# A change to a kernel

A Trainium2 kernel in raw Bass. Each change is traced through the code before it is run; then its result is given, and at the end why.

## The inputs

From the reference program:

~~~python
kernel_name = 'mk_pixart_seq_d2_seqx_r4_bc50b8'
~~~

The reference program's inputs, by name, type and shape:

~~~text
x: float32 [16, 128, 256]
cond_1024: float32 [16, 256]
ctx_1024: float32 [16, 128, 256]
L0_xcond_w_ada: float32 [256, 2304]
L0_xcond_b_ada: float32 [2304]
L0_xcond_w_qkv: float32 [256, 768]
L0_xcond_b_qkv: float32 [768]
L0_xcond_w_so: float32 [256, 256]
L0_xcond_b_so: float32 [256]
L0_xcond_w_q: float32 [256, 256]
L0_xcond_b_q: float32 [256]
L0_xcond_w_kv: float32 [256, 512]
L0_xcond_b_kv: float32 [512]
L0_xcond_w_co: float32 [256, 256]
L0_xcond_b_co: float32 [256]
L0_xcond_w_m1: float32 [256, 2048]
L0_xcond_b_m1: float32 [2048]
L0_xcond_w_m2: float32 [1024, 256]
L0_xcond_b_m2: float32 [256]
L1_xcond_Wq: float32 [256, 256]
L1_xcond_bq: float32 [256]
L1_xcond_Wkv: float32 [256, 512]
L1_xcond_bkv: float32 [512]
L1_xcond_Wp: float32 [256, 256]
L1_xcond_bp: float32 [256]
L1_xcond_Wss_q: float32 [256, 512]
L1_xcond_bss_q: float32 [512]
L1_xcond_Wss_kv: float32 [256, 512]
L1_xcond_bss_kv: float32 [512]
~~~

## The kernel

This version passes the check below. Parts that the changes do not touch are left out, as marked.

~~~python
from contextlib import ExitStack
import concourse.bass as bass
from concourse import mybir
F32 = mybir.dt.float32
ALU = mybir.AluOpType
ACT = mybir.ActivationFunctionType
AX = mybir.AxisListType
P = 128
B = 16
C = 256
CK = C // P
H = 16
D = C // H
HC = P // D
HID = 1024
HB = HID // P
SLOTS = 4
ITERS = B // SLOTS
QH = 4
PHASES = 3 * SLOTS
UNITS = PHASES * (H // QH)
RING = 6
FILLS = PHASES // RING
GONE = -(2.0 ** 127)
SELF, CROSS, LAST, MLP, CTX = range(5)
LNS = {SELF: 1e-6, CROSS: 1e-6, MLP: 1e-6, LAST: 1e-5, CTX: 1e-5}
NMOD = 4 * len(LNS)
NBIAS = 18 + 4 + 4 + 4 + 2 + 2 + 2 + 2 + 16
SCORE_AHEAD, TURN_LAG, SUM_LAG, O_LAG = 1, 3, 4, 5
SCORE_BANKS, TURN_BANKS, DENSE_BANKS = 3, 2, 2
EARLY, ON_TIME, LATE = range(3)
def dve_order(part):
    if part[0] in ("norm", "glu"):
        return EARLY
    return LATE if part[0] == "kv" or part[0] == "q" and part[1] != LAST else ON_TIME
PLAN, AHEAD = {}, {}
def _put(step, *part):
    if step < 0:
        AHEAD.setdefault(step + UNITS, []).append(part)
    else:
        PLAN.setdefault(step, []).append(part)
# ... lines 42 to 56 left out
STEPS = range(-SCORE_AHEAD, max(max(PLAN), UNITS + O_LAG - 1) + 1)
DENSE_USES = {"q": 1, "kv": 1, "turn": 1, "turn_ctx": 1, "out": 1, "up": 2}
NTH, COUNT = {}, {}
# ... lines 60 to 70 left out
DENSE, DENSE_FIRST, N_DENSE, N_FIRST = {}, {}, 0, 0
# ... lines 72 to 85 left out
GATE = {SELF: 0, CROSS: 1, MLP: 2}
N_OUT = COUNT["out"]
WEIGHTS = {("out", SELF): ("so",), ("kv", CROSS): ("kv",), ("q", CROSS): ("q",), ("out", CROSS): ("co",),
           ("up", 0): ("m1",), ("out", MLP): ("m2",), ("kv", LAST): ("lkv",), ("q", LAST): ("lq",),
           ("out", LAST): ("lp",)}
SCALED = {("q", CROSS): 2, ("q", LAST): 3}
KV_ORDER = [part[1:] for part in sorted((q for q in NTH if q[0] == "kv"), key=NTH.get)]
QUERY_BIAS = {SELF: 26, CROSS: 30, LAST: 34}
KEY_BIAS = {SELF: 28, CROSS: 32, LAST: 36}
def block_kernel(nc, a, out):
    with ExitStack() as ctx:
        def sb(name, *shape):
            return ctx.enter_context(nc.sbuf_tensor(name, list(shape), F32))
        def bank(name):
            return ctx.enter_context(nc.psum_tensor(name, [P, 512], F32))
        def sem(name):
            return ctx.enter_context(nc.semaphore(name))
# ... lines 103 to 111 left out
        l_p = sb("l_p", P, CK, C)
        w_query = {SELF: w_qkv[:, :, 0:C], CROSS: w_q[:], LAST: l_q[:]}
        w_key = {SELF: w_qkv[:, :, C:2 * C], CROSS: w_kv[:, :, 0:C], LAST: l_kv[:, :, 0:C]}
        w_value = {SELF: w_qkv[:, :, 2 * C:3 * C], CROSS: w_kv[:, :, C:2 * C], LAST: l_kv[:, :, C:2 * C]}
        w_out = {SELF: w_so, CROSS: w_co, LAST: l_p}
        b_value = sb("b_value", P, 3, C)
        b_out = sb("b_out", P, 4, C)
# ... lines 119 to 128 left out
        ctx_in = sb("ctx_in", P, SLOTS, C)
        gates = sb("gates", P, SLOTS, 3 * C)
        x_mid = sb("x_mid", P, SLOTS, C)
        x_skip = sb("x_skip", P, SLOTS, C)
        gated = sb("gated", P, C)
        x_norm = sb("x_norm", P, 3, C)
        ln_stats = sb("ln_stats", P, 4, 6)
        ln_mv = sb("ln_mv", P, 4, 2)
        ln_var = sb("ln_var", P, 4, 1)
        ln_rstd = sb("ln_rstd", P, 4, 1)
        h_t = sb("h_t", P, SLOTS, CK, P)
        ctx_t = sb("ctx_t", P, 1, CK, P)
        ctx_norm_t = sb("ctx_norm_t", P, 3, CK, P)
        q_t = sb("q_t", P, RING, CK, P)
        k_t = sb("k_t", P, 3, CK, P)
        k_blocks = sb("k_blocks", P, RING, CK, HC, P)
        v_pad = sb("v_pad", P, RING, H // 2, 2, 32)
        neg_max = sb("neg_max", P, 4, QH)
        probs = sb("probs", P, 4, QH, P)
        left = sb("left", P, 4, QH, P)
        top8 = sb("top8", P, 2, QH, 8)
        probs_t = sb("probs_t", P, 3, QH, P)
        inv_sum = sb("inv_sum", P, CK, P)
        o_t = sb("o_t", P, CK, P)
        lin_a = sb("lin_a", P, 2, 4, P)
        tanh_a = sb("tanh_a", P, 2, 4, P)
        half_b = sb("half_b", P, 2, 4, P)
        glu = sb("glu", P, HB, P)
        gate_rows = glu[0:B].rearrange("p j t -> p (j t)")[:, 0:3 * C]
        gates_dram = nc.dram_tensor("gates_dram", (B, 3 * C), F32).ap()
        FIRST = 2
        arena = k_blocks[:, FIRST:].rearrange("p r c h t -> p (r c h t)")
        NADA = 9 * C
        w_ada = arena[:, 0:CK * NADA].rearrange("p (c n) -> p c n", c=CK)
        ss_q = arena[:, CK * NADA:CK * (NADA + 2 * C)].rearrange("p (c n) -> p c n", c=CK)
        ss_kv = arena[:, CK * (NADA + 2 * C):CK * (NADA + 4 * C)].rearrange("p (c n) -> p c n", c=CK)
        spare = arena[0:B, CK * (NADA + 4 * C):]
# ... lines 166 to 169 left out
        o_bank = bank("o_bank")
        dense_bank = [bank(f"dense_bank{n}") for n in range(DENSE_BANKS)]
        o_view = o_bank[:].rearrange("p (c k t) -> p c k t", c=CK, k=2)
        cond_loaded = sem("cond_loaded")
        ada_loaded = [sem(f"ada_loaded{k}") for k in range(3)]
# ... lines 175 to 207 left out
        v_ready = sem("v_ready")
        skip_part = sem("skip_part")
        skip_ready = sem("skip_ready")
        gated_done = sem("gated_done")
        x_done = sem("x_done")
        lin_a_done = sem("lin_a_done")
        tanh_done = sem("tanh_done")
        half_b_done = sem("half_b_done")
        silu_done = sem("silu_done")
        glu_done = sem("glu_done")
        dense_ready = sem("dense_ready")
        dense_free = [sem(f"dense_free{n}") for n in range(DENSE_BANKS)]
        scores_ready = sem("scores_ready")
        topk_step = sem("topk_step")
        scored = sem("scored")
        left_ready = sem("left_ready")
        probs_ready = sem("probs_ready")
        mask_done = sem("mask_done")
        top_ready = sem("top_ready")
        turned = sem("turned")
        probs_t_ready = sem("probs_t_ready")
        o_ready = sem("o_ready")
        inv_done = sem("inv_done")
        o_t_ready = sem("o_t_ready")
        block = ctx.enter_context(nc.Block())
        def phase_of(kind, s):
            return SLOTS * kind + s
        @block.sync
        def _(sp):
            def chunks(w):
                return w.rearrange("(c p) n -> p c n", p=P)
            def rows(v):
                return v.rearrange("(c p) -> c p", p=P)
            sp.dma_start(cond, a["cond_1024"]).then_inc(cond_loaded, 16)
            at = 0
            for v in (a["L0_xcond_b_ada"], a["L1_xcond_bss_q"], a["L1_xcond_bss_kv"],
                      a["L0_xcond_b_qkv"][0:2 * C], a["L0_xcond_b_q"], a["L0_xcond_b_kv"][0:C],
# ... lines 245 to 263 left out
            def place_k(part, i):
                r = phase_of(*part[1:]) % RING
                sp.wait_ge(k_ready, i * COUNT["kv"] + NTH[part] + 1)
                for h in range(HC):
                    rows_h = slice(D * h, D * h + D)
                    sp.dma_start(k_blocks[rows_h, r, :, h, :], k_t[rows_h, NTH[part] % 3]).then_inc(k_placed[r], 16)
            for s in range(FIRST, SLOTS):
                sp.dma_start(x_in[:, s, :], a["x"][s]).then_inc(x_loaded[s], 16)
            for s in range(SLOTS):
                sp.dma_start(ctx_in[:, s, :], a["ctx_1024"][s]).then_inc(ctx_loaded[s], 16)
            for key, dst, src in (("kv", w_kv, "L0_xcond_w_kv"), ("so", w_so, "L0_xcond_w_so"),
                                  ("q", w_q, "L0_xcond_w_q"), ("lq", l_q, "L1_xcond_Wq")):
                sp.dma_start(dst[:], chunks(a[src])).then_inc(w_loaded[key], 16)
            sp.wait_ge(blocks_zeroed, 1)
            for t in sorted(AHEAD):
# ... lines 279 to 281 left out
            for n, v in enumerate((a["L0_xcond_b_so"], a["L0_xcond_b_co"], a["L1_xcond_bp"],
                                   a["L0_xcond_b_m2"])):
                sp.dma_start(b_out[:, n, :], v.partition_broadcast(P)).then_inc(b_out_loaded, 16)
            for key, dst, src in (("lkv", l_kv, "L1_xcond_Wkv"),
                                  ("m1", w_m1, "L0_xcond_w_m1"), ("co", w_co, "L0_xcond_w_co"),
                                  ("m2", w_m2, "L0_xcond_w_m2"), ("lp", l_p, "L1_xcond_Wp")):
                sp.dma_start(dst[:], chunks(a[src])).then_inc(w_loaded[key], 16)
            sp.wait_ge(setup_dve, 9)
            sp.dma_start(gates_dram, gate_rows).then_inc(gates_stored, 16)
# ... lines 291 to 295 left out
            def body(i, more):
                for t in STEPS:
                    for part in PLAN.get(t, ()):
                        name, kind, s = part
                        nxt = (i + 1) * SLOTS + s
                        if name == "kv":
                            place_k(part, i)
                            if kind == CROSS and more:
                                sp.dma_start(ctx_in[:, s, :], a["ctx_1024"][nxt]).then_inc(ctx_loaded[s], 16)
                        if name == "out":
                            if kind == LAST or more:
                                sp.wait_ge(x_done, i * N_OUT + NTH[part] + 1)
                                sp.sem_inc(sp_passed, 1)
                            if kind == LAST:
                                sp.dma_start(out[i * SLOTS + s], x_mid[:, s, :]).then_inc(y_stored, 16)
                            if kind == SELF and more:
                                sp.dma_start(x_in[:, s, :], a["x"][nxt]).then_inc(x_loaded[s], 16)
                            if kind == MLP and more:
                                sp.dma_start(gates[:, s, :], gates_dram[nxt].partition_broadcast(P)).then_inc(gates_loaded[s], 16)
                    for part in AHEAD.get(t, ()) if more else ():
                        if part[0] == "kv":
                            place_k(part, i + 1)
                sp.wait_ge(y_stored, (i + 1) * 16 * SLOTS)
                sp.sem_inc(y_gone, 1)
            with sp.Fori(0, ITERS - 1) as i:
                body(i, True)
            body(ITERS - 1, False)
        @block.gpsimd
        def _(pool):
            nc.gpsimd.memset(ident[:], 0.0).then_inc(ident_step, 1)
            pool.wait_ge(ident_step, 1)
            nc.gpsimd.affine_select(out=ident[:], in_=ident[:], compare_op=ALU.not_equal, fill=1.0,
                                    base=0, pattern=[[-1, P]], channel_multiplier=1).then_inc(consts_ready, 1)
            nc.gpsimd.memset(minus_half[:], -0.5)
            nc.gpsimd.memset(v_pad[:], 0.0)
            nc.gpsimd.memset(one_cols[:], 0.0).then_inc(ident_step, 1)
            pool.wait_ge(ident_step, 2)
            nc.gpsimd.memset(one_cols[:, 0, 0:D], 1.0)
            nc.gpsimd.memset(one_cols[:, 1, D:2 * D], 1.0).then_inc(consts_ready, 1)
            nc.gpsimd.memset(k_blocks[:, 0:FIRST], 0.0).then_inc(blocks_zeroed, 1)
            def scale_query(kind):
                key, w = {SELF: "qkv", CROSS: "q", LAST: "lq"}[kind], w_query[kind]
                pool.wait_ge(w_loaded[key], 16)
                nc.gpsimd.tensor_scalar(w, w, 0.25, 1.0, ALU.mult, ALU.mult).then_inc(w_scaled, 1)
            pool.wait_ge(consts_ready, 2)
            scale_query(SELF)
            def dense_part(part, i, base, round_, n_dense):
                name, kind, s = part
                n = NTH[part]
                if name == "stats":
                    pool.wait_ge(stats_done, i * COUNT["stats"] + n + 1)
                    pool.sem_inc(pool_passed, 1)
                    nc.gpsimd.tensor_scalar(ln_var[:, n % 4], ln_mv[:, n % 4, 1:2], LNS[kind], 1.0,
                                            ALU.add, ALU.mult).then_inc(var_done, 1)
                    pool.wait_ge(var_done, i * COUNT["stats"] + n + 1)
                    nc.gpsimd.tensor_tensor(ln_rstd[:, n % 4], ln_var[:, n % 4], minus_half[:],
                                            ALU.pow).then_inc(rstd_done, 1)
                if name == "skip":
                    x_old = x_in if kind == SELF else x_mid
                    if kind == SELF:
                        pool.wait_ge(x_loaded[s], (i + 1) * 16)
                        pool.wait_ge(gates_loaded[s], (i + 1) * 16)
                    else:
                        before = {CROSS: SELF, MLP: CROSS, LAST: MLP}[kind]
                        pool.wait_ge(x_done, i * N_OUT + NTH["out", before, s] + 1)
                    bias = b_out[:, {SELF: 0, CROSS: 1, LAST: 2, MLP: 3}[kind], :]
                    if s == 0:
                        pool.wait_ge(b_out_loaded, 4 * 16)
                    if kind in GATE:
                        g = gates[:, s, GATE[kind] * C:(GATE[kind] + 1) * C]
                        nc.gpsimd.tensor_tensor(x_skip[:, s, :], bias, g, ALU.mult).then_inc(skip_part, 1)
                        m = n - sum(1 for q in PLAN_SKIPS_LAST if q < n)
                        pool.wait_ge(skip_part, i * (COUNT["skip"] - SLOTS) + m + 1)
                        bias = x_skip[:, s, :]
                    nc.gpsimd.tensor_tensor(x_skip[:, s, :], x_old[:, s, :], bias,
                                            ALU.add).then_inc(skip_ready, 1)
                if name == "glu":
                    pool.wait_ge(silu_done, i * COUNT["glu"] + n + 1)
                    pool.wait_ge(half_b_done, i * COUNT["glu"] + n + 1)
                    nc.gpsimd.tensor_tensor(glu[:, 4 * kind:4 * kind + 4], tanh_a[:, n % 2],
                                            half_b[:, n % 2], ALU.mult).then_inc(glu_done, 1)
            def dense_parts(i, t, more, early):
                for part in PLAN.get(t, ()):
                    if (part[0] in ("stats", "glu")) == early:
                        dense_part(part, i, i * N_DENSE, i * (N_DENSE // DENSE_BANKS),
                                   (DENSE if more else DENSE_LAST)[part])
                for part in AHEAD.get(t, ()) if more else ():
                    if (part[0] in ("stats", "glu")) == early:
                        dense_part(part, i + 1, i * N_DENSE, i * (N_DENSE // DENSE_BANKS), DENSE[part])
            def body(i, more):
                for t in STEPS:
                    dense_parts(i, t, more, True)
                    if 0 <= t < UNITS and SLOTS * 4 <= t < 2 * SLOTS * 4:
                        n = t - SLOTS * 4
                        pool.wait_ge(left_ready, i * 4 * SLOTS + n + 1)
                        pool.sem_inc(pool_passed, 1)
                        nc.gpsimd.tensor_scalar(left[:, t % 4], left[:, t % 4], GONE, None,
                                                ALU.is_equal).then_inc(mask_done, 1)
                        pool.wait_ge(mask_done, i * 4 * SLOTS + n + 1)
                        pool.wait_ge(probs_ready, i * UNITS + t + 1)
                        nc.gpsimd.tensor_tensor(left[:, t % 4], left[:, t % 4], probs[:, t % 4],
                                                ALU.mult).then_inc(top_ready, 1)
                    dense_parts(i, t, more, False)
            for t in sorted(AHEAD):
                for part in AHEAD[t]:
                    dense_part(part, 0, 0, 0, DENSE_FIRST[part])
            scale_query(CROSS)
            pool.wait_ge(setup_dve, 9)
            nc.gpsimd.memset(k_blocks[:, FIRST:FIRST + 2], 0.0).then_inc(blocks_zeroed, 1)
            scale_query(LAST)
            with pool.Fori(0, ITERS - 1) as i:
                body(i, True)
            body(ITERS - 1, False)
        @block.scalar
        def _(act):
            act.wait_ge(cond_loaded, 16)
            nc.scalar.activation(cond_tanh, cond, ACT.Tanh, scale=0.5).then_inc(setup_act, 1)
            def dense_part(part, i, base, round_, n_dense):
                name, kind, s = part
                n = n_dense
                if name in ("turn", "turn_ctx"):
# ... lines 417 to 421 left out
                    d = dense_bank[n % DENSE_BANKS]
                    dst, at = (h_t[:, s], 0) if name == "turn" else (ctx_norm_t[:, s % 3], 2 * P)
                    if name == "turn_ctx":
                        nc.scalar.copy(ctx_t[:, 0].rearrange("p c t -> p (c t)"), d[:, 0:2 * P])
                    ln = {SELF: 0, CROSS: 1, MLP: 2, LAST: 3, CTX: 4}[kind]
                    for c in range(CK):
                        e = nc.scalar.activation(dst[:, c], d[:, at + P * c:at + P * c + P], ACT.Identity,
                                                 scale=mod_now[:, s, 4 * ln + c:4 * ln + c + 1],
                                                 bias=mod_now[:, s, 4 * ln + 2 + c:4 * ln + 3 + c])
                        if c == 0:
                            e.then_inc(h_ready, 1)
# ... lines 433 to 435 left out
                if name == "up":
# ... lines 437 to 441 left out
                    for j in range(4):
                        col = 46 + 4 * kind + j
                        e = nc.scalar.activation(half_b[:, m % 2, j], dense_bank[(n + 1) % DENSE_BANKS][:, P * j:P * j + P],
                                                 ACT.Identity, scale=0.5, bias=bias_cols[:, col:col + 1])
                    e.then_inc(half_b_done, 1)
                    act.wait_ge(half_b_done, i * COUNT["up"] + m + 1)
                    act.sem_inc(dense_free[(n + 1) % DENSE_BANKS], 1)
            def dense_parts(i, t, more):
                for part in PLAN.get(t, ()):
                    dense_part(part, i, i * N_DENSE, i * (N_DENSE // DENSE_BANKS),
                               (DENSE if more else DENSE_LAST)[part])
                for part in AHEAD.get(t, ()) if more else ():
                    dense_part(part, i + 1, i * N_DENSE, i * (N_DENSE // DENSE_BANKS), DENSE[part])
            def body(i, more):
                for t in STEPS:
                    u = t - TURN_LAG
                    if 0 <= u < UNITS:
                        act.wait_ge(turned, i * UNITS + u + 1)
                        nc.scalar.copy(probs_t[:, u % 3].rearrange("p h t -> p (h t)"),
                                       turn_bank[u % TURN_BANKS][:]).then_inc(probs_t_ready, 1)
                    if 0 <= t < UNITS:
                        act.wait_ge(scored, i * UNITS + t + 1)
                        for h in range(QH):
                            e = nc.scalar.activation(probs[:, t % 4, h], score_bank[t % SCORE_BANKS][:, P * h:P * h + P],
                                                     ACT.Exp, bias=neg_max[:, t % 4, h:h + 1])
                        e.then_inc(probs_ready, 1)
                    dense_parts(i, t, more)
            for t in sorted(AHEAD):
                for part in AHEAD[t]:
                    dense_part(part, 0, 0, 0, DENSE_FIRST[part])
            act.wait_ge(consts_ready, 2)
            act.wait_ge(setup_dve, 9)
            zero = one_cols[:, 0, D:D + 1]
            for r in range(FIRST + 2, RING):
                nc.scalar.copy(k_blocks[:, r].rearrange("p c h t -> p (c h t)"),
                               zero.broadcast_to([P, CK * HC * P])).then_inc(blocks_zeroed, 1)
            with act.Fori(0, ITERS - 1) as i:
                body(i, True)
            body(ITERS - 1, False)
        @block.vector
        def _(dve):
            dve.wait_ge(setup_act, 1)
            nc.vector.scalar_tensor_tensor(out=cond_silu, in0=cond_tanh, scalar=1.0, in1=cond,
                                           op0=ALU.add, op1=ALU.mult).then_inc(setup_dve, 1)
            dve.wait_ge(setup_dve, 1)
            nc.vector.tensor_scalar(cond_silu, cond_silu, 0.5, None, ALU.mult).then_inc(setup_dve, 1)
            dve.wait_ge(setup_pe, 1)
            nc.vector.tensor_copy(bias_cols[:], dense_bank[0][:, 0:NBIAS]).then_inc(setup_dve, 1)
# ... lines 490 to 497 left out
            nc.vector.tensor_copy(to_ss[:, :, 2:4], ss[:, :, 2:4])
            for kind in (SELF, CROSS, LAST):
                q = bias_cols[:, QUERY_BIAS[kind]:QUERY_BIAS[kind] + CK]
                nc.vector.tensor_scalar(q, q, 0.25, None, ALU.mult)
            nc.vector.tensor_scalar(bias_cols[:, 46:46 + HB], bias_cols[:, 46:46 + HB], 0.5, None,
                                    ALU.mult).then_inc(setup_dve, 1)
            dve.wait_ge(setup_pe, 2)
            nc.vector.tensor_copy(silu_t[:].rearrange("p c b -> p (c b)"),
# ... lines 506 to 509 left out
            mod_psum = score_bank[0][:, 0:NMOD * B].rearrange("p (j b) -> p j b", b=B)
            nc.vector.tensor_tensor(to_mod[:, 0:4], mod_psum[:, 0:4], mod_bias[:, 0:4].unsqueeze(2).broadcast_to([P, 4, B]),
                                    ALU.add).then_inc(setup_dve, 1)
            dve.wait_ge(setup_dve, 6)
# ... lines 514 to 516 left out
            def top_k(i, u):
                n = u - 4 * SLOTS
                bank_u, l = score_bank[u % SCORE_BANKS], left[:, u % 4]
                base = (i * 4 * SLOTS + n) * 4
                for h in range(QH):
                    e = nc.vector.max(top8[:, 0, h], bank_u[:, P * h:P * h + P])
                e.then_inc(topk_step, 1)
                dve.wait_ge(topk_step, base + 1)
                nc.vector.tensor_scalar(neg_max[:, u % 4].unsqueeze(2), top8[:, 0, :, 0:1], -1.0, None,
                                        ALU.mult)
                for h in range(QH):
                    e = nc.vector.match_replace(l[:, h], top8[:, 0, h], bank_u[:, P * h:P * h + P], GONE)
                e.then_inc(topk_step, 1)
                dve.wait_ge(topk_step, base + 2)
                dve.sem_inc(scored, 1)
                for h in range(QH):
                    e = nc.vector.max(top8[:, 1, h], l[:, h])
                e.then_inc(topk_step, 1)
# ... lines 535 to 541 left out
            def dense_part(part, i, base, round_, n_dense):
# ... lines 543 to 545 left out
                if name == "stats":
# ... lines 547 to 553 left out
                    else:
                        before = {CROSS: SELF, MLP: CROSS, LAST: MLP}[kind]
                        dve.wait_ge(x_done, i * N_OUT + NTH["out", before, s] + 1)
                    nc.vector.bn_stats(ln_stats[:, m % 4], src).then_inc(bn_done, 1)
                    dve.wait_ge(bn_done, i * COUNT["stats"] + m + 1)
                    dve.sem_inc(dve_passed, 1)
                    nc.vector.bn_aggr(ln_mv[:, m % 4], ln_stats[:, m % 4]).then_inc(stats_done, 1)
                if name == "norm":
# ... lines 562 to 564 left out
                    nc.vector.tensor_scalar(x_norm[:, m % 3], src, ln_mv[:, g, 0:1], ln_rstd[:, g, 0:1],
                                            ALU.subtract, ALU.mult).then_inc(norm_done, 1)
                if name == "q":
                    r = phase_of(kind, s) % RING
                    b = bias_cols[:, QUERY_BIAS[kind]:QUERY_BIAS[kind] + CK]
                    dve.wait_ge(dense_ready, base + n + 1)
                    nc.vector.tensor_tensor(q_t[:, r], d[:, 0:C].rearrange("p (c t) -> p c t", t=P),
                                            b.unsqueeze(2).broadcast_to([P, CK, P]), ALU.add).then_inc(q_ready, 1)
                    dve.wait_ge(q_ready, i * COUNT["q"] + m + 1)
                    dve.sem_inc(dense_free[n % DENSE_BANKS], 1)
                if name == "kv":
# ... lines 576 to 581 left out
                    nc.vector.tensor_tensor(k_t[:, m % 3], d[:, 0:C].rearrange("p (c t) -> p c t", t=P),
                                            b.unsqueeze(2).broadcast_to([P, CK, P]), ALU.add).then_inc(k_ready, 1)
                    v = v_pad[:, r].rearrange("p g a j -> p (g a j)").rearrange("p (g w) -> p g w", w=64)
                    for odd in range(2):
                        src = d[:, C:2 * C].rearrange("p (g a j) -> p g a j", a=2, j=D)[:, :, odd]
                        bv = b_value[:, kind].rearrange("p (g a j) -> p g a j", a=2, j=D)[:, :, odd]
                        e = nc.vector.tensor_tensor(v[:, :, 48 * odd:48 * odd + D], src, bv, ALU.add)
                    e.then_inc(v_ready, 1)
                    dve.wait_ge(v_ready, i * COUNT["kv"] + m + 1)
                    dve.sem_inc(dense_free[n % DENSE_BANKS], 1)
                if name == "out":
                    dve.wait_ge(dense_ready, base + n + 1)
                    skip = i * COUNT["skip"] + NTH["skip", kind, s] + 1
                    if kind == LAST:
# ... lines 596 to 599 left out
                        dve.sem_inc(dense_free[n % DENSE_BANKS], 1)
                    else:
                        g = gates[:, s, GATE[kind] * C:(GATE[kind] + 1) * C]
                        dve.wait_ge(gates_loaded[s], (i + 1) * 16)
                        nc.vector.tensor_tensor(gated[:], d[:, 0:C], g, ALU.mult).then_inc(dense_free[n % DENSE_BANKS], 1)
                        dve.wait_ge(dense_free[n % DENSE_BANKS], round_ + n // DENSE_BANKS + 2)
                        dve.wait_ge(skip_ready, skip)
# ... lines 607 to 610 left out
                if name == "up":
                    dve.wait_ge(dense_ready, base + n + 1)
                    b = bias_cols[:, 38 + 4 * kind:42 + 4 * kind]
                    nc.vector.tensor_tensor(lin_a[:, m % 2], d[:].rearrange("p (j t) -> p j t", t=P),
                                            b.unsqueeze(2).broadcast_to([P, 4, P]), ALU.add).then_inc(lin_a_done, 1)
                    dve.wait_ge(lin_a_done, i * COUNT["up"] + m + 1)
                    dve.sem_inc(dense_free[n % DENSE_BANKS], 1)
                if name == "glu":
                    dve.wait_ge(tanh_done, i * COUNT["glu"] + m + 1)
                    nc.vector.scalar_tensor_tensor(
                        out=tanh_a[:, m % 2].rearrange("p j t -> p (j t)"),
                        in0=tanh_a[:, m % 2].rearrange("p j t -> p (j t)"), scalar=1.0,
                        in1=lin_a[:, m % 2].rearrange("p j t -> p (j t)"),
                        op0=ALU.add, op1=ALU.mult).then_inc(silu_done, 1)
            def dense_parts(i, t, more, when):
                for part in PLAN.get(t, ()):
                    if dve_order(part) == when:
                        dense_part(part, i, i * N_DENSE, i * (N_DENSE // DENSE_BANKS),
                                   (DENSE if more else DENSE_LAST)[part])
                for part in AHEAD.get(t, ()) if more else ():
                    if dve_order(part) == when:
                        dense_part(part, i + 1, i * N_DENSE, i * (N_DENSE // DENSE_BANKS), DENSE[part])
            def body(i, more):
                for t in STEPS:
                    dense_parts(i, t, more, EARLY)
                    u = t - O_LAG
                    if 0 <= u < UNITS and u % 4 == 3:
                        ph = u // 4
                        dve.wait_ge(o_ready, i * PHASES + ph + 1)
                        nc.vector.reciprocal(inv_sum[:], o_view[:, :, 1]).then_inc(inv_done, 1)
                        dve.wait_ge(inv_done, i * PHASES + ph + 1)
                        nc.vector.tensor_tensor(o_t[:], o_view[:, :, 0], inv_sum[:], ALU.mult).then_inc(o_t_ready, 1)
                    if 0 <= t < UNITS:
                        dve.wait_ge(scores_ready, i * UNITS + t + 1)
                        dve.sem_inc(dve_passed, 1)
                        if t // (4 * SLOTS) == CROSS:
                            top_k(i, t)
                        else:
                            nc.vector.tensor_reduce(neg_max[:, t % 4], score_bank[t % SCORE_BANKS][:].rearrange("p (h t) -> p h t", t=P),
                                                    AX.X, ALU.max, negate=True).then_inc(scored, 1)
                    dense_parts(i, t - 1, more, LATE)
                    dense_parts(i, t, more, ON_TIME)
            for t in sorted(AHEAD):
                for part in AHEAD[t]:
                    dense_part(part, 0, 0, 0, DENSE_FIRST[part])
            dve.wait_ge(setup_pe, 4)
            nc.vector.tensor_tensor(to_mod[:, 4:], mod_psum[:, 4:], mod_bias[:, 4:].unsqueeze(2).broadcast_to([P, NMOD - 4, B]),
                                    ALU.add).then_inc(setup_dve, 1)
            dve.wait_ge(gate_bias_loaded, 16)
            dve.wait_ge(setup_pe, 5)
            nc.vector.tensor_tensor(gate_rows[:, 0:2 * C], score_bank[1][0:B, :], gate_bias[:, 0:2 * C],
                                    ALU.add).then_inc(setup_dve, 1)
            nc.vector.tensor_tensor(gate_rows[:, 2 * C:3 * C], score_bank[2][0:B, 0:C], gate_bias[:, 2 * C:3 * C],
                                    ALU.add).then_inc(setup_dve, 1)
            dve.wait_ge(setup_dve, 9)
            with dve.Fori(0, ITERS - 1) as i:
                body(i, True)
            body(ITERS - 1, False)
        @block.tensor
        def _(pe):
            pe.wait_ge(consts_ready, 1)
            pe.wait_ge(rows_loaded, 9 * 16)
            nc.tensor.transpose(dense_bank[0][:, 0:NBIAS], bias_rows[:], ident[0:NBIAS, 0:NBIAS]).then_inc(setup_pe, 1)
            pe.wait_ge(setup_dve, 2)
            for c in range(CK):
                e = nc.tensor.transpose(dense_bank[1][:, B * c:B * c + B], cond_silu[:, P * c:P * c + P], ident[0:B, 0:B])
            e.then_inc(setup_pe, 1)
            pe.wait_ge(setup_dve, 5)
            def modulate(first, w):
                for j, block_w in enumerate(w, first):
                    for c in range(CK):
                        e = nc.tensor.matmul(score_bank[0][:, B * j:B * j + B], block_w[:, c], silu_t[:, c],
                                             start=(c == 0), stop=(c == CK - 1))
                return e
            def ada_blocks(k):
                return [w_ada[:, :, C * m + P * c:C * m + P * c + P] for m in (3 * k + 1, 3 * k) for c in range(CK)]
# ... lines 687 to 690 left out
            def dense_part(part, i, base, round_, n_dense):
# ... lines 692 to 701 left out
                if name == "turn":
                    pe.wait_ge(norm_done, i * COUNT["norm"] + NTH["norm", kind, s] + 1)
                    g = NTH["norm", kind, s] % 3
                    for c in range(CK):
                        e = nc.tensor.transpose(d[:, P * c:P * c + P], x_norm[:, g, P * c:P * c + P], ident[:])
                    e.then_inc(dense_ready, 1)
                if name == "turn_ctx":
                    pe.wait_ge(norm_done, i * COUNT["norm"] + NTH["norm", kind, s] + 1)
                    g = NTH["norm", kind, s] % 3
                    for c in range(CK):
                        nc.tensor.transpose(d[:, P * c:P * c + P], ctx_in[:, s, P * c:P * c + P], ident[:])
                    for c in range(CK):
                        e = nc.tensor.transpose(d[:, P * (2 + c):P * (3 + c)], x_norm[:, g, P * c:P * c + P], ident[:])
                    e.then_inc(dense_ready, 1)
                if name == "q":
                    pe.wait_ge(h_ready, (i * COUNT["turn"] + NTH["turn", kind, s] + 1) * 2)
                    for j in range(CK):
                        for c in range(CK):
                            e = nc.tensor.matmul(d[:, P * j:P * j + P], w_query[kind][:, c, P * j:P * j + P],
                                                 h_t[:, s, c], start=(c == 0), stop=(c == CK - 1))
                    e.then_inc(dense_ready, 1)
                if name == "kv":
                    src = {SELF: h_t[:, s], CROSS: ctx_t[:, 0], LAST: ctx_norm_t[:, s % 3]}[kind]
                    turn = ("turn", SELF, s) if kind == SELF else ("turn_ctx", CTX, s)
                    pe.wait_ge(h_ready, (i * COUNT["turn"] + NTH[turn] + 1) * 2)
                    for j in range(CK):
                        for c in range(CK):
                            nc.tensor.matmul(d[:, P * j:P * j + P], w_key[kind][:, c, P * j:P * j + P],
                                             src[:, c], start=(c == 0), stop=(c == CK - 1))
                    for c in range(CK):
                        e = nc.tensor.matmul(d[:, C:2 * C], src[:, c], w_value[kind][:, c],
                                             start=(c == 0), stop=(c == CK - 1))
                    e.then_inc(dense_ready, 1)
                if name == "out" and kind != MLP:
                    pe.wait_ge(o_t_ready, i * PHASES + phase_of(kind, s) + 1)
                    for c in range(CK):
                        e = nc.tensor.matmul(d[:, 0:C], o_t[:, c], w_out[kind][:, c],
                                             start=(c == 0), stop=(c == CK - 1))
                    e.then_inc(dense_ready, 1)
                if name == "up":
                    if kind == 0:
                        pe.wait_ge(h_ready, (i * COUNT["turn"] + NTH["turn", MLP, s] + 1) * 2)
                    for lin in range(2):
# ... lines 745 to 747 left out
                        for j in range(4):
                            at = HID * lin + P * (4 * kind + j)
                            for c in range(CK):
                                e = nc.tensor.matmul(d[:, P * j:P * j + P], w_m1[:, c, at:at + P], h_t[:, s, c],
                                                     start=(c == 0), stop=(c == CK - 1))
                        e.then_inc(dense_ready, 1)
                if name == "out" and kind == MLP:
                    for j in range(HB):
                        if j % 4 == 0:
                            pe.wait_ge(glu_done, i * COUNT["glu"] + NTH["glu", j // 4, s] + 1)
                        e = nc.tensor.matmul(d[:, 0:C], glu[:, j], w_m2[:, j],
                                             start=(j == 0), stop=(j == HB - 1))
                    e.then_inc(dense_ready, 1)
            def dense_parts(i, t, more):
                for part in PLAN.get(t, ()):
                    dense_part(part, i, i * N_DENSE, i * (N_DENSE // DENSE_BANKS),
                               (DENSE if more else DENSE_LAST)[part])
                for part in AHEAD.get(t, ()) if more else ():
                    dense_part(part, i + 1, i * N_DENSE, i * (N_DENSE // DENSE_BANKS), DENSE[part])
            def body(i, more):
                for t in STEPS:
                    u = t - TURN_LAG
                    if 0 <= u < UNITS:
                        if u // (4 * SLOTS) == CROSS:
                            pe.wait_ge(top_ready, i * 4 * SLOTS + u - 4 * SLOTS + 1)
                            src = left
                        else:
                            pe.wait_ge(probs_ready, i * UNITS + u + 1)
                            src = probs
                        if u >= TURN_BANKS:
                            pe.wait_ge(probs_t_ready, i * UNITS + u - TURN_BANKS + 1)
                        for h in range(QH):
                            e = nc.tensor.transpose(turn_bank[u % TURN_BANKS][:, P * h:P * h + P], src[:, u % 4, h], ident[:])
                        e.then_inc(turned, 1)
                    u = t + SCORE_AHEAD
                    if 0 <= u < UNITS:
                        ph, c, blk = u // 4, u % 4 // 2, 4 * (u % 2)
                        kind, s, r = ph // SLOTS, ph % SLOTS, ph % RING
                        if u % 4 == 0:
                            pe.wait_ge(q_ready, i * COUNT["q"] + NTH["q", kind, s] + 1)
                            pe.wait_ge(k_placed[r], i * FILLS * 16 * HC + 16 * HC * (ph // RING + 1))
                        if u >= SCORE_BANKS:
                            pe.wait_ge(probs_ready, i * UNITS + u - SCORE_BANKS + 1)
                        nc.tensor.matmul(score_bank[u % SCORE_BANKS][:], q_t[:, r, c],
                                         k_blocks[:, r, c, blk:blk + 4].rearrange("p h t -> p (h t)"),
                                         start=True, stop=True).then_inc(scores_ready, 1)
                    u = t - SUM_LAG
                    if 0 <= u < UNITS:
                        ph, c = u // 4, u % 4 // 2
                        kind, s, r = ph // SLOTS, ph % SLOTS, ph % RING
                        if u % 4 == 0:
                            pe.wait_ge(v_ready, i * COUNT["kv"] + NTH["kv", kind, s] + 1)
                            if ph:
                                pe.wait_ge(o_t_ready, i * PHASES + ph)
                        pe.wait_ge(probs_t_ready, i * UNITS + u + 1)
                        for what in range(2):
                            for g in range(2):
                                lane = 32 * (2 * (u % 2) + g)
                                for odd in range(2):
                                    w = v_pad[:, r, 2 * (u % 4) + g, odd] if what == 0 else one_cols[:, odd]
                                    e = nc.tensor.matmul(o_view[lane:lane + 32, c, what], w, probs_t[:, u % 3, 2 * g + odd],
                                                         start=(odd == 0), stop=(odd == 1))
                        if u % 4 == 3:
                            e.then_inc(o_ready, 1)
                    dense_parts(i, t, more)
            for t in sorted(AHEAD):
                for part in AHEAD[t]:
                    if part == ("turn", SELF, 1):
                        for k in range(1, 3):
                            pe.wait_ge(ada_loaded[k], 16)
                            modulate(4 * k, ada_blocks(k))
                    dense_part(part, 0, 0, 0, DENSE_FIRST[part])
            pe.wait_ge(ss_loaded, 2 * 16)
            modulate(12, [w[:, :, P * c:P * c + P] for w in (ss_q, ss_kv) for c in range(4)]).then_inc(setup_pe, 1)
            for k in range(3):
                dst = score_bank[1][0:B, C * k:C * k + C] if k < 2 else score_bank[2][0:B, 0:C]
                for c in range(CK):
                    e = nc.tensor.matmul(dst, silu_t[:, c], w_ada[:, c, C * (3 * k + 2):C * (3 * k + 3)],
                                         start=(c == 0), stop=(c == CK - 1))
            e.then_inc(setup_pe, 1)
# ... lines 828 to 832 left out
PLAN_SKIPS_LAST = [NTH["skip", LAST, s] for s in range(SLOTS)]
_INS = ["x", "cond_1024", "ctx_1024", "L0_xcond_w_ada", "L0_xcond_b_ada", "L0_xcond_w_qkv", "L0_xcond_b_qkv",
# ... lines 835 to 838 left out
def kernel(**inputs):
# ... lines 840 to 845 left out
    for name in _INS:
        arr = np.ascontiguousarray(inputs[name])
        arrays[f"in_{name}"] = arr
        aps[name] = nc.dram_tensor(f"in_{name}", arr.shape, _mybir.dt.from_np(arr.dtype), kind="ExternalInput").ap()
    out = nc.dram_tensor("out_y", (B, P, C), F32, kind="ExternalOutput").ap()
# ... lines 851 to 854 left out
~~~

## The check

Each version is built for the chip and then run in the instruction-level simulator with its race detector on. The run must end, and the outputs must be finite and agree with the reference within bounds. A version can fail by a data race, a semaphore race, a deadlock, NaN or inf, wrong values, a read of memory that it has not written, or a refusal by the build. The simulator fills memory that was never written with NaN and refuses most reads of bytes that still belong to an earlier tile. The race detector takes semaphore waits and drains, with what follows from them, as order. Queue order serves between TensorE's matmuls and transposes, except in the row-tile case below; on another engine it does not order a compute instruction's write after an earlier compute instruction's read, whatever the distance. It also counts as data races, when nothing orders them, two engines on one PSUM bank and 32-partition quadrant, reads included; two matmuls from different row tiles of one tiling mode into one bank and quadrant; and two Pool instructions in which different Q7 cores both read or both write the same 16 partitions, the cores being counted from each operand's start partition. A wait on an engine's compute instruction covers its earlier compute instructions. Most reads of SBUF or PSUM bytes last written under another tensor's name are refused, padding included.

## Change 1, to the kernel above

~~~diff
--- before.py
+++ after.py
@@ -144,6 +144,7 @@
         k_blocks = sb("k_blocks", P, RING, CK, HC, P)
         v_pad = sb("v_pad", P, RING, H // 2, 2, 32)
         neg_max = sb("neg_max", P, 4, QH)
+        row_sum = sb("row_sum", P, 4, QH)
         probs = sb("probs", P, 4, QH, P)
         left = sb("left", P, 4, QH, P)
         top8 = sb("top8", P, 2, QH, 8)
@@ -223,7 +224,8 @@
         left_ready = sem("left_ready")
         probs_ready = sem("probs_ready")
         mask_done = sem("mask_done")
-        top_ready = sem("top_ready")
+        inv_row_done = sem("inv_row_done")
+        weights_ready = sem("weights_ready")
         turned = sem("turned")
         probs_t_ready = sem("probs_t_ready")
         o_ready = sem("o_ready")
@@ -385,6 +387,13 @@
             def body(i, more):
                 for t in STEPS:
                     dense_parts(i, t, more, True)
+                    u = t - 1
+                    if 0 <= u < UNITS and u // (4 * SLOTS) != CROSS:
+                        n = u if u < 4 * SLOTS else u - 4 * SLOTS
+                        pool.wait_ge(inv_row_done, i * (UNITS - 4 * SLOTS) + n + 1)
+                        nc.gpsimd.tensor_tensor(probs[:, u % 4], probs[:, u % 4],
+                                                row_sum[:, u % 4].unsqueeze(2).broadcast_to([P, QH, P]),
+                                                ALU.mult).then_inc(weights_ready, 1)
                     if 0 <= t < UNITS and SLOTS * 4 <= t < 2 * SLOTS * 4:
                         n = t - SLOTS * 4
                         pool.wait_ge(left_ready, i * 4 * SLOTS + n + 1)
@@ -394,7 +403,7 @@
                         pool.wait_ge(mask_done, i * 4 * SLOTS + n + 1)
                         pool.wait_ge(probs_ready, i * UNITS + t + 1)
                         nc.gpsimd.tensor_tensor(left[:, t % 4], left[:, t % 4], probs[:, t % 4],
-                                                ALU.mult).then_inc(top_ready, 1)
+                                                ALU.mult).then_inc(weights_ready, 1)
                     dense_parts(i, t, more, False)
             for t in sorted(AHEAD):
                 for part in AHEAD[t]:
@@ -463,7 +472,8 @@
                         act.wait_ge(scored, i * UNITS + t + 1)
                         for h in range(QH):
                             e = nc.scalar.activation(probs[:, t % 4, h], score_bank[t % SCORE_BANKS][:, P * h:P * h + P],
-                                                     ACT.Exp, bias=neg_max[:, t % 4, h:h + 1])
+                                                     ACT.Exp, bias=neg_max[:, t % 4, h:h + 1],
+                                                     accum_out=row_sum[:, t % 4, h:h + 1])
                         e.then_inc(probs_ready, 1)
                     dense_parts(i, t, more)
             for t in sorted(AHEAD):
@@ -637,9 +647,12 @@
                     if 0 <= u < UNITS and u % 4 == 3:
                         ph = u // 4
                         dve.wait_ge(o_ready, i * PHASES + ph + 1)
-                        nc.vector.reciprocal(inv_sum[:], o_view[:, :, 1]).then_inc(inv_done, 1)
-                        dve.wait_ge(inv_done, i * PHASES + ph + 1)
-                        nc.vector.tensor_tensor(o_t[:], o_view[:, :, 0], inv_sum[:], ALU.mult).then_inc(o_t_ready, 1)
+                        if ph // SLOTS == CROSS:
+                            nc.vector.reciprocal(inv_sum[:], o_view[:, :, 1]).then_inc(inv_done, 1)
+                            dve.wait_ge(inv_done, i * SLOTS + ph % SLOTS + 1)
+                            nc.vector.tensor_tensor(o_t[:], o_view[:, :, 0], inv_sum[:], ALU.mult).then_inc(o_t_ready, 1)
+                        else:
+                            nc.vector.tensor_copy(o_t[:], o_view[:, :, 0]).then_inc(o_t_ready, 1)
                     if 0 <= t < UNITS:
                         dve.wait_ge(scores_ready, i * UNITS + t + 1)
                         dve.sem_inc(dve_passed, 1)
@@ -648,6 +661,10 @@
                         else:
                             nc.vector.tensor_reduce(neg_max[:, t % 4], score_bank[t % SCORE_BANKS][:].rearrange("p (h t) -> p h t", t=P),
                                                     AX.X, ALU.max, negate=True).then_inc(scored, 1)
+                    u = t - 1
+                    if 0 <= u < UNITS and u // (4 * SLOTS) != CROSS:
+                        dve.wait_ge(probs_ready, i * UNITS + u + 1)
+                        nc.vector.reciprocal(row_sum[:, u % 4], row_sum[:, u % 4]).then_inc(inv_row_done, 1)
                     dense_parts(i, t - 1, more, LATE)
                     dense_parts(i, t, more, ON_TIME)
             for t in sorted(AHEAD):
@@ -768,12 +785,8 @@
                 for t in STEPS:
                     u = t - TURN_LAG
                     if 0 <= u < UNITS:
-                        if u // (4 * SLOTS) == CROSS:
-                            pe.wait_ge(top_ready, i * 4 * SLOTS + u - 4 * SLOTS + 1)
-                            src = left
-                        else:
-                            pe.wait_ge(probs_ready, i * UNITS + u + 1)
-                            src = probs
+                        pe.wait_ge(weights_ready, i * UNITS + u + 1)
+                        src = left if u // (4 * SLOTS) == CROSS else probs
                         if u >= TURN_BANKS:
                             pe.wait_ge(probs_t_ready, i * UNITS + u - TURN_BANKS + 1)
                         for h in range(QH):
@@ -800,7 +813,7 @@
                             if ph:
                                 pe.wait_ge(o_t_ready, i * PHASES + ph)
                         pe.wait_ge(probs_t_ready, i * UNITS + u + 1)
-                        for what in range(2):
+                        for what in range(2 if kind == CROSS else 1):
                             for g in range(2):
                                 lane = 32 * (2 * (u % 2) + g)
                                 for odd in range(2):
~~~

### Trace

1. The diff, hunk by hunk.
 - New SBUF `row_sum` [P, 4, QH], 64 bytes a partition.
 - `top_ready` goes; `inv_row_done` and `weights_ready` arrive.
 - Pool: at step t, for u = t-1 outside CROSS, `probs[:, u % 4]` is multiplied in place by `row_sum`; `weights_ready` is incremented.
 - Pool, CROSS product: now increments `weights_ready`.
 - ACT: each Exp gains `accum_out=row_sum[:, t % 4, h:h + 1]`.
 - DVE output: CROSS keeps the division with `inv_done` recounted; the others copy `o_view[:, :, 0]` to `o_t`.
 - DVE: in-place reciprocal of `row_sum` for u = t-1, `inv_row_done`.
 - PE turn: one wait on `weights_ready`. PE sums: `what` runs over 1 except in CROSS.

2. Constants: SLOTS 4, PHASES 12, UNITS 48. SELF has units 0..15, CROSS 16..31, LAST 32..47. `STEPS` runs from -1 to at least UNITS + O_LAG - 1 = 52, so u = t-1 = 47 is reached at t = 48. No unit is lost on Pool or DVE.

3. Does `weights_ready` count in unit order? Pool at t = 1..15 gives units 0..14. At t = 16 the new block comes first (u = 15, count 16), then the CROSS block for unit 16 (count 17). At t = 31 unit 31 makes 32; at t = 32 u = 31 is CROSS and skipped; at t = 33 unit 32 makes 33; t = 48 makes 48. PE's `i * UNITS + u + 1` matches every one. Only Pool increments it, so no other increment can meet the wait.

4. `inv_row_done`: u 0..15 gives n 0..15, u 32..47 gives n 16..31; 32 an iteration, equal to `UNITS - 4 * SLOTS`. DVE issues in the same order. `inv_done` is now incremented four times an iteration, and `i * SLOTS + ph % SLOTS + 1` gives 1..4 for ph 4..7. Both close, with one incrementing engine each.

5. Who writes `row_sum` before its first read? ACT's four Exps write the four columns of slot u % 4; the last increments `probs_ready`, and DVE waits `probs_ready >= i * UNITS + u + 1`. The wait covers the three earlier Exps. The ScalarE tables page of the Trainium skill states that the accumulator output sums the fp32 results along the free dimension; each h has its own instruction and column. DVE then inverts in place, and Pool waits `inv_row_done`. Pool's wait on DVE also carries ACT's `probs` writes, because DVE had waited on them. CROSS sums are written and never read, which is harmless.

6. Can ACT overwrite `probs` or `row_sum` slot t % 4 while unit t-4 is still in use? In ACT's body the copy for u = t-3 comes first, with `act.wait_ge(turned, i * UNITS + u + 1)`. At t = 4 it waits for turned 2, covering unit 0's transposes, which PE issued earlier. PE had waited `weights_ready` for unit 0, hence Pool's read of `row_sum` and write of `probs`, hence DVE's reciprocal. At t = 20 it waits for turned 18, covering CROSS unit 16: Pool read its `probs` before `weights_ready`. Across iterations, ACT copies unit 47 at t = 50, before the next t = 0. Reads and writes are therefore all ordered before reuse.

7. Do removed waits leave anything bare? PE formerly waited `probs_ready` before transposing; `weights_ready` implies it by step 5, and in CROSS by Pool's own `probs_ready` wait. Score bank reuse keeps its own `probs_ready` wait for u - 3. `left[:, u % 4]` is rewritten in `top_k` after `scores_ready` for u, whose matmul PE issues at step u-1 after the transposes of unit u-4, so that stays ordered. Part of `top_k` is left out; no unseen line is judged.

8. Do the new waits close a cycle? At DVE step t the reciprocal for t-1 needs ACT's Exp at step t-1. That follows ACT's copy for t-4, PE's turn at step t-1 and Pool's product for t-4 at step t-3, which needs DVE's reciprocal at step t-3. This goes backwards in steps. ACT's dense work of step t-2 precedes that Exp and needs PE dense of t-2, whose inputs and bank releases from DVE come by step t-1: LATE parts of t-2 run in DVE step t-1, after a reciprocal that needs only Exp t-2.

9. Pool's early parts precede the product. At Pool step t-2 a `stats` part needs DVE ON_TIME work of t-2, and `glu` needs DVE EARLY work of t-2 with ACT's earlier `up`. The product for t-3 is consumed by PE at step t. A `skip` at Pool step t-3 needs an `x_done` that DVE reaches in its ordinary step. PLAN's own lines are left out, so exact placement cannot be listed, but `dve_order` puts `glu` and `norm` ahead of `up` and `stats` within a step, so their producers lie in earlier steps. No cycle appears in the printed waits.

10. PSUM. With `what` = 0 only, `o_view[:, :, 1]` is not written outside CROSS and is not read there. In CROSS both halves are written in four lanes and both c before `o_ready`. Each odd pair is adjacent: start at odd 0, accumulate at odd 1. A later start clears bits and not data, as the PSUM page says. `e` is bound when u % 4 == 3. `tensor_copy` carries `o_t_ready`, and PE waits on it before the next phase's sums, so bank reads and writes stay apart.

11. `o_t` reuse: the copy writes after `o_ready`, as the old multiply did; the dropped `inv_done` wait was DVE on itself and ordered nothing against PE. `inv_sum` reuse in CROSS: `o_ready` for ph follows PE's `o_t_ready` wait for ph-1, so the earlier read is done.

12. Legality and values. Pool's operands are SBUF, `row_sum` broadcast to [P, QH, P] with a zero step over keys; all start at partition 0, so the Q7 cores keep their own partitions. DVE's reciprocal is SBUF to SBUF over 4 elements. `o_t` and `o_view[:, :, 0]` are both [P, 2, 128]. Queries lie on partitions, since `q_t` is stationary, so the free-dim sum is the softmax denominator for each query and head. Scaling before the transpose equals dividing after. An Exp with the row maximum subtracted includes a 1, so the sum is positive. The space growth is 64 bytes; the full total cannot be formed.

13. Weighing: counts agree, slot reuse closes and no cycle is visible. The riskiest new access is Pool's in-place write of `probs` against PE's transpose and ACT's next Exp; `pe.wait_ge(weights_ready, i * UNITS + u + 1)` and ACT's `turned` wait close it. The forecast is a pass, with left-out plan lines and the space total as residual doubt.

Verdict before the run: it passes the check (chance of passing: 87 in 100).

### Result

The version passed the check.

## Why change 1 passed

A near version failed with a data race:

~~~text
PsumBankConflict: PSUM bank conflict (core 0): PE WRITE(o_bank) and the earlier DVE READ(o_bank) both use PSUM bank 5, partitions 0-31, and nothing orders them: the earlier instruction is DVE instruction #64 and engine PE is only synchronized with DVE instructions through #62.
Prior Instruction I-3005 : DVE TensorCopy wait:S[o_ready]>=R[DVE_tmp_3002] out=[dt.float32@o_t_set:[[256, 128], [1, 256]]] in=[dt.float32@o_bank_set:[[512, 128], [256, 2], [1, 128]]]  update:S[o_t_ready]++1
[cut]
~~~

From that version to this one:

~~~diff
--- before.py
+++ after.py
@@ -653,5 +653,5 @@
                             nc.vector.tensor_tensor(o_t[:], o_view[:, :, 0], inv_sum[:], ALU.mult).then_inc(o_t_ready, 1)
                         else:
-                            nc.vector.tensor_copy(o_t[:], o_view[:, :, ph % 2]).then_inc(o_t_ready, 1)
+                            nc.vector.tensor_copy(o_t[:], o_view[:, :, 0]).then_inc(o_t_ready, 1)
                     if 0 <= t < UNITS:
                         dve.wait_ge(scores_ready, i * UNITS + t + 1)
@@ -811,7 +811,6 @@
                         if u % 4 == 0:
                             pe.wait_ge(v_ready, i * COUNT["kv"] + NTH["kv", kind, s] + 1)
-                            turns = kind != CROSS and (ph - 1) // SLOTS != CROSS
-                            if ph > turns:
-                                pe.wait_ge(o_t_ready, i * PHASES + ph - turns)
+                            if ph:
+                                pe.wait_ge(o_t_ready, i * PHASES + ph)
                         pe.wait_ge(probs_t_ready, i * UNITS + u + 1)
                         for what in range(2 if kind == CROSS else 1):
@@ -820,6 +819,5 @@
                                 for odd in range(2):
                                     w = v_pad[:, r, 2 * (u % 4) + g, odd] if what == 0 else one_cols[:, odd]
-                                    place = what if kind == CROSS else ph % 2
-                                    e = nc.tensor.matmul(o_view[lane:lane + 32, c, place], w, probs_t[:, u % 3, 2 * g + odd],
+                                    e = nc.tensor.matmul(o_view[lane:lane + 32, c, what], w, probs_t[:, u % 3, 2 * g + odd],
                                                          start=(odd == 0), stop=(odd == 1))
                         if u % 4 == 3:
~~~

The riskiest spot is `o_bank`. Outside CROSS only `o_view[:, :, 0]` is now used, which makes the idle half look like a free second buffer. Both halves lie in one PSUM bank, though: `bank` allocates `[P, 512]` F32, 2 KiB. The passing version keeps `if ph:` / `pe.wait_ge(o_t_ready, i * PHASES + ph)`, so within an iteration PE begins a phase's sums only after DVE's last read of `o_bank` for the previous phase (the `tensor_copy`, or in CROSS the multiply) has completed.

The near version used the idle half. It alternated `ph % 2` as the place and, where `turns` is true, waited for `o_t_ready` one phase less. For ph = 1 in iteration 0 that means no wait; for ph = 2 it means a count of 1. PE could then write one half while DVE's copy still read the other.

The message reports such a pair: `PE WRITE(o_bank)` against `DVE READ(o_bank)`, a `TensorCopy`, bank 5, partitions 0-31, with PE synchronized only through #62 and the read at #64. Which phase it was, and which half PE wrote, is not printed.

The deciding rule is in the message and in the Trainium skill's PSUM page: two engines on one bank and 32-partition quadrant must be ordered, even on disjoint columns. The page reports `PSUM_COLLISION` on trn2 for such a pair. The near version on a chip: not run.

The trace in hindsight. The forecast was right. Step 10 decided it for the bank: `tensor_copy` carries `o_t_ready`, and PE waits on it before the next phase's sums. Steps 3, 5 and 6 closed the new Pool product and the `row_sum` hand-over; recounting gives 16, 17, 32, 33 and 48 for `weights_ready`.

Step 9 rested partly on a guess: the left-out PLAN lines place the `glu`, `norm` and `skip` parts, and `dve_order` alone does not show that their producers lie in earlier steps. The pass settles the doubts about deadlock and SBUF space in this version. Step 13 ranked the in-place `probs` write as riskiest, while the near version broke at `o_bank`, which step 10 had already closed.

To carry over. When a change stops using part of a PSUM bank, check that any reuse of the freed columns still waits for the other engine's read of that bank and quadrant: disjoint columns are not a second buffer.
